# A change to a kernel

A Trainium2 kernel in Tile. Each change is traced through the code before it is run; then its result is given, and at the end why.

## The inputs

From the reference program:

~~~python
kernel_name = 'mk_adj_preln_d2_adj_64_8a1050'
~~~

The reference program's inputs, by name, type and shape:

~~~text
x: float32 [4096, 64]
adj: float32 [4096, 4096]
L0_gnn_weight: float32 [64, 64]
L0_gnn_bias: float32 [64]
L1_gnn_weight: float32 [64, 64]
L1_gnn_bias: float32 [64]
~~~

## The kernel

This version passes the check below. Parts that the changes do not touch are left out, as marked.

~~~python
import math
from contextlib import ExitStack
import numpy as np
import concourse.bass as bass
import concourse.tile as tile
from concourse import mybir
from concourse.masks import make_identity, make_lower_triangular
from concourse._compat import with_exitstack
F32 = mybir.dt.float32
BF16 = mybir.dt.bfloat16
F8 = mybir.dt.float8e4
AF = mybir.ActivationFunctionType
ALU = mybir.AluOpType
AX = mybir.AxisListType
PSUM = bass.MemoryType.PSUM
P = 128
LN_EPS = 1e-5
MIN_NORM = 1e-15
DEG_MIN = 1e-8
MAX_NEIGH = 100.0
CLIP2 = 2.0 * math.atanh(float(np.float32(1.0 - 1e-5)))
HALF_CLIP2 = float(np.float32(CLIP2 / 2.0))
CLIP2 = 2.0 * HALF_CLIP2
U_MIN = 2e-4
U_SLOPE = 2.0 * (2.0 / 3.0 - 8.0 / 15.0 * U_MIN)
Y_MIN = 2.0 ** -24
B_MIN = 1e-7
LN_SHIFT = 34
LN2 = math.log(2.0)
BIG = 128.0
W_SHIFT = 26
# ... lines 32 to 34 left out
QB = 8
GRP = 16
CAND = 24
ELL = 8
EXTRA = 8
TAILW = CAND - ELL + EXTRA
SUB = 40
REST = 64
TB = 2
MAXT = 3
ROW1 = 4096.0
NH = 2
W8_SHIFT = 14
ONE = 14
LD = 3
DIG = 5
CNT0 = 288
MAX_DEG = 30
TANH_LOW = 0.09
TANH_C = [-1 / 3, 2 / 15, -17 / 315, 62 / 2835, -1382 / 155925, 21844 / 6081075]
TANH_TOP = 20.0
# ... lines 56 to 66 left out
):
    nc = tc.nc
    N, D = x.shape
    NB = N // P
    SB = 4
    SW = SB * P
    NS = NB // SB
    DA = D + 2
    x_v = x.rearrange("(b p) c -> p b c", p=P)
    out_v = out.rearrange("(b p) c -> p b c", p=P)
    const = ctx.enter_context(tc.tile_pool(name="const", bufs=1))
    maskp = ctx.enter_context(tc.tile_pool(name="mask", bufs=1))
    vp = ctx.enter_context(tc.tile_pool(name="vp", bufs=1, space=bass.MemoryType.DRAM))
    nc.scalar.preload_act_table_set("natural_log_exp_and_others")
    ident = const.tile([P, P], F32, name="ident")
    make_identity(nc, ident)
    ones = const.tile([P, P], F32, name="ones")
    nc.vector.memset(ones, 1.0)
    shp_c = const.tile([P, 1], F32, name="shp_c")
    nc.vector.memset(shp_c, 0.5 * LN_SHIFT * LN2)
    shm_c = const.tile([P, 1], F32, name="shm_c")
    nc.vector.memset(shm_c, -0.5 * LN_SHIFT * LN2)
    low_c = const.tile([P, 1], F32, name="low_c")
    nc.vector.memset(low_c, U_SLOPE * U_MIN)
    one_deg = const.tile([P, D + 3], BF16, name="one_deg")
    nc.vector.memset(one_deg, 0.0)
    nc.vector.memset(one_deg[:, D + 2 : D + 3], 1.0)
    ident_b = const.tile([P, P], BF16, name="ident_b")
    nc.vector.tensor_copy(ident_b, ident)
    w0_sb = const.tile([D, D], F32, name="w0_sb")
    nc.scalar.dma_start(out=w0_sb, in_=w0)
    w1_sb = const.tile([D, D], F32, name="w1_sb")
    nc.scalar.dma_start(out=w1_sb, in_=w1)
    b0_sb = const.tile([P, D], F32, name="b0_sb")
    nc.scalar.dma_start(out=b0_sb, in_=b0.partition_broadcast(P))
    b1_sb = const.tile([P, D], F32, name="b1_sb")
    nc.scalar.dma_start(out=b1_sb, in_=b1.partition_broadcast(P))
    def cols(t, n=D):
        return t.unsqueeze(2).to_broadcast([t.shape[0], t.shape[1], n])
    def layernorm_relu(pool, xin, h, sq):
        mean = pool.tile([P, NB], F32, name="ln_mean")
        ve = pool.tile([P, NB], F32, name="ln_ve")
        r = pool.tile([P, NB], F32, name="ln_r")
        t = pool.tile([P, NB], F32, name="ln_t")
# ... lines 111 to 123 left out
    masks = [maskp.tile([P, NB, SW], F8, name=f"mask{s}") for s in range(NS)]
    v_dram = vp.tile([N, D], F32, name="v_dram")
    with ExitStack() as l0:
        keep = l0.enter_context(tc.tile_pool(name="keep", bufs=1))
        hb = keep.tile([P, NB, DA + 1], F32, name="hb")
        lhs = keep.tile([DA, N], F32, name="lhs")
        bv = keep.tile([P, NB], F32, name="bv")
        ab = keep.tile([P, NB], F32, name="ab")
        rb = keep.tile([P, NB], F32, name="rb")
        sg = keep.tile([P, NB], F32, name="sg")
        nsg = keep.tile([P, NB], F32, name="nsg")
        kap = keep.tile([P, NB], F32, name="kap")
        with tc.tile_pool(name="prep", bufs=1) as prep, tc.tile_pool(
            name="prep_ps", bufs=2, space=PSUM
        ) as pps:
            xin = prep.tile([P, NB, D], F32, name="xin")
            nc.sync.dma_start(out=xin, in_=x_v)
            h = prep.tile([P, NB, D], F32, name="h")
            sq = prep.tile([P, NB, D], F32, name="sq")
            x2 = prep.tile([P, NB], F32, name="x2")
# ... lines 144 to 159 left out
            for g in range(NS):
                tp = pps.tile([P, SW], F32, name="tp")
# ... lines 162 to 164 left out
        adjp = l0.enter_context(tc.tile_pool(name="adjp", bufs=4))
        work = l0.enter_context(tc.tile_pool(name="work", bufs=4))
        work3 = l0.enter_context(tc.tile_pool(name="work3", bufs=3))
        work2 = l0.enter_context(tc.tile_pool(name="work2", bufs=2))
        side = l0.enter_context(tc.tile_pool(name="side", bufs=2))
        fin = l0.enter_context(tc.tile_pool(name="fin", bufs=1))
        ps_u = l0.enter_context(tc.tile_pool(name="ps_u", bufs=2, space=PSUM))
        ps_a = l0.enter_context(tc.tile_pool(name="ps_a", bufs=2, space=PSUM))
        ps_g = l0.enter_context(tc.tile_pool(name="ps_g", bufs=2, space=PSUM))
        ps_m = l0.enter_context(tc.tile_pool(name="ps_m", bufs=2, space=PSUM))
        def group(s):
            hb2 = fin.tile([P, SB, DA], F32, name="hb2")
# ... lines 177 to 180 left out
            tp = ps_m.tile([P, SW], F32, name="mi")
            for k in range(SB):
                nc.tensor.transpose(tp[0:DA, bass.ts(k, P)], hb2[:, k, :], ident)
            rhs = side.tile([DA, SW], F32, name="rhs")
            nc.scalar.copy(rhs, tp[0:DA, :])
            sp = ps_m.tile([P, SW], F32, name="mi")
            for k in range(SB):
                dg = fin.tile([P, P], F32, name="dg")
                b = s * SB + k
                nc.vector.tensor_scalar(dg, ident, sg[:, b : b + 1], None, ALU.mult)
                nc.tensor.matmul(sp[:, bass.ts(k, P)], lhsT=ones, rhs=dg, start=True, stop=True)
            sgb = side.tile([P, SW], BF16, name="sgb")
            nc.scalar.copy(sgb, sp)
            return {
                "rhs": rhs,
                "sgb": sgb,
                "g": ps_g.tile([P, SW], F32, name="g"),
            }
        def load(s, j):
            a_sb = adjp.tile([P, SB, P], F32, name="a_sb")
            nc.sync.dma_start(
                out=a_sb,
                in_=adj[bass.ts(s, SW), bass.ts(j, P)].rearrange("(b p) f -> p b f", p=P),
            )
            return a_sb
        def distance(t):
            j, gr = t["j"], t["gr"]
            u_ps = ps_u.tile([P, SW], F32, name="u_ps")
# ... lines 209 to 211 left out
            t["u"] = u = work.tile([P, SW], F32, name="u")
            t["q"] = q = work3.tile([P, SW], F32, name="q")
            t["d"] = d = work3.tile([P, SW], F32, name="d")
            t["r"] = r = work.tile([P, SW], F32, name="r")
# ... lines 216 to 222 left out
        def sum_roots(t):
            nc.gpsimd.tensor_tensor(t["u"], t["u"], t["q"], ALU.add)
        def arcsinh(t):
            nc.scalar.activation(t["u"], t["u"], AF.Ln, bias=1.0, scale=2.0)
        def clip(t):
            j, u, q = t["j"], t["u"], t["q"]
            nc.vector.tensor_scalar(
                q, t["gr"]["sgb"], nsg[:, j : j + 1], HALF_CLIP2, ALU.mult, ALU.add
            )
            nc.vector.scalar_tensor_tensor(u, u, CLIP2, q, ALU.min, ALU.max)
        def weigh_edges(t):
            nc.gpsimd.tensor_tensor(t["r"], t["u"], t["r"], ALU.mult)
            nc.gpsimd.tensor_tensor(t["r"], t["r"], t["d"], ALU.add)
        def transpose(t):
            a_ps = ps_a.tile([P, SW], BF16, name="a_ps")
            upper = t["a"].bitcast(BF16)
            for k in range(SB):
                nc.tensor.transpose(a_ps[:, bass.ts(k, P)], upper[:, k, 1 : 2 * P : 2], ident_b)
            nc.scalar.activation(masks[t["s"]][:, t["j"], :], a_ps, AF.Copy, saturate=False)
        def aggregate(t):
            s, j, r = t["s"], t["j"], t["r"]
            at = masks[s][:, j, :]
            g = t["gr"]["g"][0 : DA + 1, :]
            nc.tensor.matmul(g, lhsT=one_deg, rhs=at, start=(j == 0), stop=False)
            nc.vector.tensor_tensor(r, at, r, ALU.mult)
            nc.tensor.matmul(g, lhsT=hb[:, j, :], rhs=r, start=False, stop=(j == NB - 1))
        def finish(s, gr):
            bs = bass.ts(s, SB)
            gs = fin.tile([DA + 1, SW], F32, name="gs")
            nc.scalar.copy(gs, gr["g"][0 : DA + 1, :])
            gp = ps_m.tile([P, SW], F32, name="mi")
# ... lines 254 to 256 left out
            gc = fin.tile([P, SB, DA + 1], F32, name="gc")
            nc.vector.tensor_copy(gc, gpv)
            kd = fin.tile([P, SB], F32, name="kd")
            av = fin.tile([P, SB], F32, name="av")
            dt = fin.tile([P, SB], F32, name="dt")
            tmp = fin.tile([P, SB, D], F32, name="tmp")
# ... lines 263 to 280 left out
            tp = ps_m.tile([P, SW], F32, name="mi")
            for k in range(SB):
                nc.tensor.transpose(tp[0:D, bass.ts(k, P)], tmp[:, k, :], ident)
            at = fin.tile([DA + 1, SW], F32, name="gs")
            nc.scalar.copy(at[0:D, :], tp[0:D, :])
            tr = ps_m.tile([P, SW], F32, name="mi")
# ... lines 287 to 326 left out
    l1 = ctx.enter_context(tc.tile_pool(name="l1", bufs=1))
    x1 = l1.tile([P, NB, D], F32, name="x1")
    sup = l1.tile([P, NB, 2 * D], BF16, name="sup")
    sup3 = l1.tile([P, NB, D], BF16, name="sup3")
    tri_f = l1.tile([P, P], F32, name="tri_f")
    make_lower_triangular(nc, tri_f, val=1.0, diag=False)
    nc.vector.scalar_tensor_tensor(tri_f, ident, -BIG, tri_f, ALU.mult, ALU.add)
    before = l1.tile([P, P], BF16, name="before")
    nc.vector.tensor_copy(before, tri_f)
    rest = l1.tile([P, P], BF16, name="rest")
    nc.vector.tensor_scalar(rest, tri_f, -1.0, 1.0, ALU.mult, ALU.add)
    w_c = l1.tile([P, 1], F32, name="w_c")
    nc.vector.memset(w_c, -(BIG + W_SHIFT) * LN2)
    pair = l1.tile([P, D], F32, name="pair")
    nc.vector.tensor_tensor(pair, ident[:, 0:D], ident[:, D : 2 * D], ALU.add)
    rows = l1.tile([P, NB], mybir.dt.int32, name="rows")
    nc.gpsimd.iota(rows, pattern=[[P, NB]], base=0, channel_multiplier=1)
    with tc.tile_pool(name="mid", bufs=1) as mid, tc.tile_pool(name="mid2", bufs=2) as mid2, tc.tile_pool(
        name="mid_ps", bufs=2, space=PSUM
    ) as mps:
        nc.sync.dma_start(out=x1, in_=x_v)
        h = mid.tile([P, NB, D], F32, name="h1")
        sq = mid.tile([P, NB, D], F32, name="sq1")
        vn = mid.tile([P, NB], F32, name="vn")
        th = mid.tile([P, NB], F32, name="th")
        v_all = mid.tile([P, NB, D], F32, name="v_all")
# ... lines 353 to 369 left out
        for g in range(NS):
            bs = bass.ts(g, SB)
            tp = mps.tile([P, SW], F32, name="tp1")
            for k in range(SB):
                nc.tensor.transpose(tp[0:D, bass.ts(k, P)], h[:, g * SB + k, :], ident)
            ht = mid2.tile([D, SW], F32, name="ht")
            nc.scalar.copy(ht, tp[0:D, :])
            sp = mps.tile([P, SB, D], F32, name="sp1")
            for k in range(SB):
                nc.tensor.matmul(
                    sp[:, k, :], lhsT=ht[:, bass.ts(k, P)], rhs=w1_sb, start=True, stop=True
                )
            res = mid2.tile([P, SB, D], F32, name="res")
            nc.vector.tensor_copy(res, sp)
            parts = [sup[:, bs, 0:D], sup[:, bs, D : 2 * D], sup3[:, bs, :]]
            for n, part in enumerate(parts):
# ... lines 386 to 389 left out
    wk = ctx.enter_context(tc.tile_pool(name="wk", bufs=8))
    fk = ctx.enter_context(tc.tile_pool(name="fk", bufs=2))
    def write(s, o_ps, pool):
        bs = bass.ts(s, SB)
        ot = fk.tile([P, SW], F32, name="ot")
        nc.scalar.mul(ot, o_ps, 2.0**W_SHIFT)
        rp = pool.tile([P, SW], F32, name=f"t{s % 4}")
# ... lines 397 to 401 left out
        o_sb = fk.tile([P, SB, D], F32, name="o_sb")
        nc.vector.tensor_tensor(o_sb, rpv, x1[:, bs, :], ALU.add)
        nc.sync.dma_start(out=out_v[:, bs, :], in_=o_sb)
    for half in range(2):
        with tc.tile_pool(name=f"ps_t{half}", bufs=1, space=PSUM) as ps_t, tc.tile_pool(
            name=f"ps_o{half}", bufs=1, space=PSUM
        ) as ps_o:
            groups = range(half * 4, half * 4 + 4)
            t_ps = {s: ps_t.tile([P, SW], F32, name=f"t{s % 4}") for s in groups}
            o_ps = {s: ps_o.tile([P, SW], F32, name=f"o{s % 4}") for s in groups}
            def gather(j, ws):
                for s, w in ws.items():
                    nc.tensor.matmul(
# ... lines 415 to 425 left out
            with tc.manual_schedule():
                prev = None
                for j in reversed(range(NB)):
# ... lines 429 to 437 left out
                    if prev is not None:
                        gather(*prev)
                    ws = {}
                    for s in groups:
                        ws[s] = wk.tile([P, SW], BF16, name="w")
# ... lines 443 to 453 left out
                    prev = (j, ws)
                gather(*prev)
            for s in groups:
                write(s, o_ps[s], ps_t)
@with_exitstack
def kernel_body(
# ... lines 460 to 468 left out
):
    nc = tc.nc
    N, D = x.shape
    NB = N // P
    NQ = NB // QB
    QR = QB * P
    DT = D + 1
    JH = NB // NH
    HC = N // NH
    NG = N // GRP
    GB = P // GRP
    NSL = 2 * ELL + MAXT * TB
    SB = 4
    SW = SB * P
# ... lines 483 to 485 left out
    def nodes(v, b, n):
        h, j = divmod(b, JH)
        return v[:, h, j : j + n, :]
    dram = ctx.enter_context(tc.tile_pool(name="dram", bufs=1, space=bass.MemoryType.DRAM))
    tab_d = dram.tile([N, DT], F32, name="tab_d")
    hp_d = dram.tile([P, NB, 3 * DT], BF16, name="hp_d")
    tl_d = [dram.tile([QB, P, TAILW], F32, name=f"tl_d{q}") for q in range(NQ)]
    ta_d = [dram.tile([P, SUB], F32, name=f"ta_d{q}") for q in range(NQ)]
    flag_d = dram.tile([1, 1], I32, name="flag_d")
    tab_v = tab_d.rearrange("(p b) c -> p b c", b=NB)
    with ExitStack() as fast:
        fast.enter_context(tc.block(name="lists", schedule_with_timeline_sim=True))
        const = fast.enter_context(tc.tile_pool(name="const", bufs=1))
        maskp = fast.enter_context(tc.tile_pool(name="mask", bufs=1))
        nc.scalar.preload_act_table_set("natural_log_exp_and_others")
        ident = const.tile([P, P], F32, name="ident")
        make_identity(nc, ident)
        ident_b = const.tile([P, P], BF16, name="ident_b")
        nc.vector.tensor_copy(ident_b, ident)
        shp_c = const.tile([P, 1], F32, name="shp_c")
        nc.vector.memset(shp_c, 0.5 * LN_SHIFT * LN2)
        shm_c = const.tile([P, 1], F32, name="shm_c")
        nc.vector.memset(shm_c, -0.5 * LN_SHIFT * LN2)
        w_c = const.tile([P, 1], F32, name="w_c")
        nc.vector.memset(w_c, (W8_SHIFT + 1) * LN2)
        b0_sb = const.tile([P, D], F32, name="b0_sb")
        nc.scalar.dma_start(out=b0_sb, in_=b0.partition_broadcast(P))
        b1_sb = const.tile([P, D], F32, name="b1_sb")
        nc.scalar.dma_start(out=b1_sb, in_=b1.partition_broadcast(P))
        w0_sb = const.tile([D, D], F32, name="w0_sb")
        nc.scalar.dma_start(out=w0_sb, in_=w0)
        w1_sb = const.tile([D, D], F32, name="w1_sb")
        nc.scalar.dma_start(out=w1_sb, in_=w1)
        w1n_sb = const.tile([D, D], F32, name="w1n_sb")
        nc.vector.tensor_scalar(w1n_sb, w1_sb, -1.0, None, ALU.mult)
        tri = const.tile([P, P], BF16, name="tri")
        ones_b = const.tile([P, P], BF16, name="ones_b")
        nc.vector.memset(ones_b, 1.0)
        last = const.tile([P, P], F8W, name="last")
        part_i = const.tile([P, 1], I32, name="part_i")
        nc.gpsimd.iota(part_i, pattern=[[0, 1]], base=0, channel_multiplier=1)
        grp_i = const.tile([P, 1], I32, name="grp_i")
        nc.vector.tensor_scalar(grp_i, part_i, GB - 1, None, ALU.bitwise_and)
        grp = const.tile([P, 1], F32, name="grp")
        nc.vector.tensor_copy(grp, grp_i)
        col8_i = const.tile([P, GB], I32, name="col8_i")
        nc.gpsimd.iota(col8_i, pattern=[[1, GB]], base=0, channel_multiplier=0)
        gm = const.tile([P, GB], F32, name="gm")
        nc.vector.tensor_scalar(gm, col8_i, grp, None, ALU.is_equal)
        pw_i = const.tile([P, 1], I32, name="pw_i")
# ... lines 536 to 538 left out
        pk = const.tile([P, 2, 32], BF16, name="pk")
        nc.vector.memset(pk, 0.0)
        nc.vector.tensor_scalar(pk[:, 0, 0:GB], gm, pw_i.bitcast(F32), None, ALU.mult)
        gn = const.tile([1, CNT0 + NH * 32], BF16, name="gn")
        ones_r = const.tile([1, P], BF16, name="ones_r")
        nc.vector.memset(ones_r, 1.0)
        ones_c = const.tile([P, 1], F32, name="ones_c")
        nc.vector.memset(ones_c, 1.0)
        row_b = const.tile([P, 1], F32, name="row_b")
        nc.vector.tensor_copy(row_b, part_i)
        nc.vector.tensor_scalar(row_b, row_b, ROW1, ROW1 - NG, ALU.mult, ALU.add)
        row128 = const.tile([P, P], BF16, name="row128")
        full = const.tile([P, NQ, 6], F32, name="full")
        nc.vector.memset(full, 0.0)
        bv = const.tile([P, NB], F32, name="bv")
        kap = const.tile([P, NB], F32, name="kap")
        srb = const.tile([P, NB], F32, name="srb")
        deg = const.tile([P, NB], F32, name="deg")
        ell_v = const.tile([P, NB, ELL], F32, name="ell_v")
        ell_i = const.tile([P, NB, ELL], I32, name="ell_i")
        tail_i = const.tile([P, NB, TB], I32, name="tail_i")
        tail_r = const.tile([P, NB, TB], F32, name="tail_r")
        acc = const.tile([P, NB, D], F32, name="acc")
        def cols(t, n=D):
            return t.unsqueeze(2).to_broadcast([t.shape[0], t.shape[1], n])
        def layernorm_relu(pool, xin, h, sq):
            nb = xin.shape[1]
            mean = pool.tile([P, nb], F32, name="ln_mean")
            ve = pool.tile([P, nb], F32, name="ln_ve")
            r = pool.tile([P, nb], F32, name="ln_r")
            t = pool.tile([P, nb], F32, name="ln_t")
# ... lines 570 to 582 left out
        def tanh_over(pool, s):
            rn, n, th, p = (pool.tile(list(s.shape), F32, name=f"th_{k}") for k in "rntp")
# ... lines 585 to 607 left out
        masks = [maskp.tile([P, NB, QR], F8W, name=f"mask{q}") for q in range(NQ)]
        adjp = fast.enter_context(tc.tile_pool(name="adjp", bufs=1))
        room = adjp.tile([P, LD * HC], F32, name="room")
        lst = fast.enter_context(tc.tile_pool(name="lst", bufs=1))
        prep = fast.enter_context(tc.tile_pool(name="prep", bufs=2))
# ... lines 613 to 623 left out
        f_i = late2[:, NG : NG + 32].bitcast(I32)
        nc.gpsimd.iota(f_i, pattern=[[1, 32]], base=0, channel_multiplier=0)
        pf_i = late2[:, NG + 32 : NG + 33].bitcast(I32)
        pf = late2[:, NG + 33 : NG + 34]
        nc.vector.tensor_scalar(pf_i, part_i, 31, None, ALU.bitwise_and)
        nc.vector.tensor_copy(pf, pf_i)
        pd_i = late2[:, NG + 34 : NG + 35].bitcast(I32)
        nc.vector.tensor_scalar(pd_i, part_i, 5, None, ALU.logical_shift_right)
        nc.vector.tensor_scalar(pd_i, pd_i, DIG, 127 + ONE, ALU.mult, ALU.add)
        nc.vector.tensor_scalar(pd_i, pd_i, 23, None, ALU.logical_shift_left)
        f_e = late2[:, NG + 64 : NG + 96]
        nc.vector.tensor_scalar(f_e, f_i, pf, None, ALU.is_equal)
        nc.vector.tensor_scalar(pk[:, 1, :], f_e, pd_i.bitcast(F32), None, ALU.mult)
        row_i = late2[:, 2 * NG : 2 * NG + P].bitcast(I32)
        nc.gpsimd.iota(row_i, pattern=[[1, P]], base=1, channel_multiplier=0)
        nc.vector.tensor_copy(row128, row_i)
        tri_f = late2[:, 2 * NG + P : 2 * NG + 2 * P]
        make_lower_triangular(nc, tri_f, val=1.0, diag=True)
        nc.vector.tensor_copy(tri, tri_f)
        nc.vector.tensor_scalar(
            last,
            ident[:, P - 1 : P].to_broadcast([P, P]),
            2.0 ** (W8_SHIFT + 1),
            None,
            ALU.mult,
            saturate=False,
        )
        late = masks[NQ - 1].bitcast(F32).rearrange("p b c -> p (b c)")
        def part(at, n):
            return late[:, at : at + NB * n].rearrange("p (b c) -> p b c", c=n)
        xin = part(0, D)
        tab = part(NB * D, DT)
        sq = part(NB * (D + DT), D)
        halves = [slice(n * JH, (n + 1) * JH) for n in range(NH)]
        for n, bs in enumerate(halves):
            nc.sync.dma_start(out=xin[:, bs], in_=x_v[:, n])
        for bs in halves:
            h, sqh = tab[:, bs, 1:DT], sq[:, bs]
            x2, ab, sg = (prep.tile([P, JH], F32, name=n) for n in ("x2", "ab", "sg"))
            layernorm_relu(prep, xin[:, bs], h, sqh)
            nc.scalar.activation(sqh, h, AF.Square)
            nc.vector.tensor_reduce(x2, sqh, AX.X, ALU.add)
            nc.vector.tensor_scalar(bv[:, bs], x2, -1.0, 1.0, ALU.mult, ALU.add)
            nc.vector.tensor_scalar(ab, bv[:, bs], -1.0, None, ALU.mult)
            nc.vector.scalar_tensor_tensor(ab, bv[:, bs], B_MIN, ab, ALU.max, ALU.max)
            nc.vector.reciprocal(ab, ab)
            nc.vector.tensor_scalar(sg, bv[:, bs], 0.0, 2.0, ALU.is_ge, ALU.mult)
            nc.vector.scalar_tensor_tensor(srb[:, bs], sg, -1.0, ab, ALU.add, ALU.mult)
            nc.vector.tensor_copy(tab[:, bs, 0], srb[:, bs])
            nc.gpsimd.dma_start(out=tab_v[:, bs], in_=tab[:, bs])
        def expanded():
            nc.vector.tensor_scalar(kap, bv, MIN_NORM, 0.5, ALU.max, ALU.mult)
            hp = masks[NQ - 2].bitcast(BF16).rearrange("p b c -> p (b c)")[:, 0 : NB * 3 * DT]
            hp = hp.rearrange("p (b n c) -> p b n c", n=3, c=DT)
            for n in range(3):
                nc.vector.tensor_copy(hp[:, :, n, :], tab)
                if n < 2:
                    nc.vector.tensor_tensor(tab, tab, hp[:, :, n, :], ALU.subtract)
            nc.sync.dma_start(out=hp_d, in_=hp.rearrange("p b n c -> p b (n c)"))
        def start_out():
            nc.scalar.copy(acc, b1_sb.unsqueeze(1).to_broadcast([P, NB, D]))
        gp = fast.enter_context(tc.tile_pool(name="gp", bufs=2))
        blk = fast.enter_context(tc.tile_pool(name="blk", bufs=1))
        blk2 = fast.enter_context(tc.tile_pool(name="blk2", bufs=2))
        yp = fast.enter_context(tc.tile_pool(name="yp", bufs=3))
        mid = fast.enter_context(tc.tile_pool(name="mid", bufs=1))
        ps_a = fast.enter_context(tc.tile_pool(name="ps_a", bufs=2, space=PSUM))
        ps_w = fast.enter_context(tc.tile_pool(name="ps_w", bufs=2, space=PSUM))
        ps_t = fast.enter_context(tc.tile_pool(name="ps_t", bufs=1, space=PSUM))
        ps_o = fast.enter_context(tc.tile_pool(name="ps_o", bufs=1, space=PSUM))
        ps_s = fast.enter_context(tc.tile_pool(name="ps_s", bufs=1, space=PSUM))
        ps_m = fast.enter_context(tc.tile_pool(name="ps_m", bufs=1, space=PSUM))
        EARLY = {"middle":30,"search":30,"fetch_words":30,"tail_rows":30,"differ":30,"weigh":30,"total":30,"total_tail":30,"ell_lists":30,"tail_split":20,"tail_first":20,"tail_second":20,"gather":30,"fetch":30}
        st = {}
        groups = [(0, 8), (8, 8), (16, 8), (24, 6), (30, 2)]
        sums = [(0, 16, (0, 1)), (16, 7, (2,)), (23, 6, (3,)), (29, 3, (4,))]
        def bf(at, n):
            return room[:, at : at + n // 2].bitcast(BF16)
        W3 = 3 * D
        sup, o = [], 0
        for c, (_, nb, _) in enumerate(sums):
            n = nb + (c == len(sums) - 1)
            sup.append(bf(o, n * W3).rearrange("p (b c) -> p b c", c=W3))
            o += n * W3 // 2
        hx = []
        for _ in range(2):
            hx.append((room[:, o : o + QB * DT], room[:, o + QB * DT : o + QB * DT + SW]))
            o += QB * DT + SW
        ht_w = room[0:D, o : o + SW + P]
        o += SW + P
        ht_first = room[0:D, o : o + P]
        ones_f = room[D : D + 1, o : o + P]
        ht_shift = room[0:D, o + P : o + 2 * P + 1]
        assert o + 2 * P < LD * HC
        def load(rb, h, n):
            k = (NH * rb + h) % LD
            a_sb = room[:, k * HC : (k + 1) * HC]
            if n == 0:
                for m in range(2):
                    nc.sync.dma_start(
                        out=a_sb[:, bass.ts(m, HC // 2)],
                        in_=adj_v[rb // JH, rb % JH, :, h * HC + m * HC // 2 : h * HC + (m + 1) * HC // 2],
                    )
            a_ps = ps_a.tile([P, QB, P], BF16, name="a_ps")
            upper = a_sb.bitcast(BF16)
            for k in range(QB):
                e = 2 * (QB * n + k) + 1
                nc.tensor.transpose(a_ps[:, k, :], upper[:, e : 2 * HC : 2 * JH], ident_b)
            q, b = divmod(rb, QB)
            j0 = h * JH + n * QB
            nc.scalar.activation(
                masks[q][:, j0 : j0 + QB, bass.ts(b, P)],
                a_ps,
                AF.Copy,
                scale=2.0**-ONE,
                saturate=False,
            )
        def pack(rb, h, n):
            q, b = divmod(rb, QB)
            if h == 0 and n == 0:
                st["words", rb] = ps_w.tile([P, SW], F32, name="words")
                nc.tensor.matmul(
                    st["words", rb][:, 0 : CNT0 + 32 * NH],
                    lhsT=ones_r,
                    rhs=gn,
                    start=True,
                    stop=True,
                )
            words = st["words", rb]
            for j in range(h * JH + n * QB, h * JH + n * QB + QB):
                w = words[:, j * GB : j * GB + 32]
                w = bass.AP(
                    w.tensor, w.offset, [w.ap[0], [CNT0 + 32 * h - j * GB, 2], [1, 32]]
                )
                nc.tensor.matmul(
                    w,
                    lhsT=masks[q][:, j, bass.ts(b, P)],
                    rhs=pk,
                    start=False,
                    stop=True,
                    skip_group_check=True,
                )
        def fetch_words(rb):
            st["wsb", rb] = lst.tile([P, NG], F32, name="wsb")
            nc.scalar.copy(st["wsb", rb], st["words", rb][:, 0:NG])
            if rb % 2 == 0:
                st["cn", rb // 2] = lst.tile([P, 2, NH * 32], F32, name="cn")
            nc.scalar.copy(
                st["cn", rb // 2][:, rb % 2, :], st["words", rb][:, CNT0 : CNT0 + 32 * NH]
            )
        def counts(rb):
            cn = st["cn", rb // 2].bitcast(I32).rearrange("p r (h f) -> p (r h) f", h=NH)
            dg = lst.tile([P, 2 * NH, P // 32, 32], I32, name="dg")
            for d in range(P // 32):
# ... lines 778 to 780 left out
            db = st["db", rb // 2] = lst.tile([P, 2 * NH, P], BF16, name="db")
# ... lines 782 to 788 left out
        def seeds(rb):
            q, b = divmod(rb, QB)
            db = st["db", rb // 2]
            rp = ps_t.tile([P, NH, 2, P], BF16, name="t")
            for r in range(2):
                for h in range(NH):
                    nc.tensor.transpose(rp[:, h, r, :], db[:, r * NH + h, :], ident_b)
            rt = lst.tile([P, NH, 2 * P], BF16, name="rt")
            nc.scalar.copy(rt, rp.rearrange("p h r i -> p h (r i)"))
            t = ps_t.tile([P, NH, 2 * P], F32, name="t")
# ... lines 799 to 806 left out
        def search(rb):
            q, b = divmod(rb, QB)
            if b == 0:
                st["cand", q] = lst.tile([P, QB, CAND], F32, name="cand")
            src = st["wsb", rb]
            for r in range(CAND // 8):
                top = st["cand", q][:, b, r * 8 : r * 8 + 8]
                nc.vector.max(out=top, in_=src)
                if r < CAND // 8 - 1:
                    nc.vector.match_replace(
                        out=src, in_to_replace=top, in_values=src, imm_value=0.0
                    )
        def ell_lists(rb, nb):
            q, b = divmod(rb, QB)
            w = st["cand", q][:, b : b + nb, 0:ELL]
            r2 = slice(rb, rb + nb)
            ci = lst.tile([P, 4, ELL], I32, name="ci4")[:, 0:nb]
            e = lst.tile([P, 4, ELL], I32, name="e4")[:, 0:nb]
            kk = lst.tile([P, 4, ELL], F32, name="kk4")[:, 0:nb]
            t = lst.tile([P, 4, ELL], F32, name="t4")[:, 0:nb]
# ... lines 827 to 833 left out
        def tail_split(q):
            cand = st["cand", q]
            fl = full[:, q, :]
            bs = bass.ts(q, QB)
            nc.vector.tensor_reduce(fl[:, 0:1], cand[:, :, CAND - 1], AX.X, ALU.max)
            nc.vector.tensor_scalar(fl[:, 0:1], fl[:, 0:1], 1.0 / NG, None, ALU.mult)
            NC = QB * CAND
            scr = blk.tile([P, NSL, DT], F32, name="d").rearrange("p s c -> p (s c)")
# ... lines 842 to 865 left out
            ex = lst.tile([P, QB, EXTRA], F32, name="ex")
# ... lines 867 to 871 left out
            tl = lst.tile([P, QB, TAILW], F32, name="tl")
            NL = CAND - ELL
# ... lines 874 to 880 left out
        def tail_first(q):
            ti = lst.tile([P, 8 * TAILW], F32, name="tl")
# ... lines 883 to 885 left out
            ta = lst.tile([P, SUB], F32, name="ta")
# ... lines 887 to 894 left out
            tac = lst.tile([P, 4, SUB // 4], F32, name="tac")
            nc.vector.tensor_copy(tac, ta.rearrange("p (m k) -> p k m", k=4))
            nc.sync.dma_start(out=ta_d[q], in_=tac.rearrange("p k m -> p (k m)"))
        def tail_second(q):
            M = SUB // 4
            GW = P // 8
            tb_i = lst.tile([4 * QB, GW * M], F32, name="tb_i")
# ... lines 902 to 907 left out
            tb = lst.tile([4 * QB, REST], F32, name="tb")
# ... lines 909 to 916 left out
            lt = lst.tile([32, REST], F32, name="lt")
            nc.vector.transpose(lt, tb)
            lv = lt.rearrange("p (s t n b) -> p s n b t", s=2, t=TB, n=2)
            li = lst.tile([P, QB, TB], I32, name="li")
# ... lines 921 to 928 left out
        def fetch(u):
            rb = u["ell"]
            hi = blk2.tile([P, 2, DT], F32, name="hi")
            u["hi"] = hi[:, :, 1:DT]
            nc.scalar.dma_start(out=hi, in_=tab_v[:, rb : rb + 2, :])
            if u["tail"]:
                t0, nt = u["tail"]
                u["mr"] = blk.tile([P, MAXT * TB, P], F32, name="mr")
# ... lines 937 to 941 left out
        def gather(u):
            rb = u["ell"]
            g = u["g"] = gp.tile([P, NSL, DT], F32, name="g")
# ... lines 945 to 956 left out
        def tail_rows(u):
# ... lines 958 to 961 left out
            oh = u["oh"] = blk.tile([P, MAXT * TB, P], BF16, name="oh")
# ... lines 963 to 971 left out
            mp = ps_m.tile([P, MAXT * TB, P], BF16, name="mi")
# ... lines 973 to 976 left out
            sel = u["sel"] = ps_s.tile([P, MAXT * TB, DT], F32, name="sel")
# ... lines 978 to 987 left out
        def differ(u):
            g, rb, ns = u["g"], u["ell"], u["ns"]
            d = u["d"] = blk.tile([P, NSL, DT], F32, name="d")
# ... lines 991 to 996 left out
            w = u["w"] = blk.tile([P, NSL], F32, name="w")
# ... lines 998 to 1009 left out
            rj = u["rj"] = blk.tile([P, NSL], F32, name="rj")
            wn = w[:, 0:ns]
            nc.scalar.activation(rj[:, 0:ns], wn, AF.Abs)
            s1 = u["s1"] = blk.tile([P, NSL], F32, name="s1")
            s2 = u["s2"] = blk.tile([P, NSL], F32, name="s2")
# ... lines 1015 to 1019 left out
        def weigh(u, stage):
            d, ns = u["d"], u["ns"]
            if stage == 0:
                for n in ("u", "q_", "r", "dd"):
                    u[n] = blk.tile([P, NSL], F32, name=n)
# ... lines 1025 to 1041 left out
            else:
                nc.vector.scalar_tensor_tensor(uu, uu, CLIP2, s2, ALU.min, ALU.max)
                nc.vector.tensor_tensor(r, uu, r, ALU.mult)
                nc.vector.scalar_tensor_tensor(r, dd, U_SLOPE * U_MIN, r, ALU.add, ALU.add)
                nc.vector.tensor_tensor(r, r, rj, ALU.mult)
        def total(u):
            d, rb, ns, r = (u[k] for k in ("d", "ell", "ns", "r"))
            q, b = divmod(rb, QB)
            if b == 0:
                st["y", q] = yp.tile([P, QB, DT], F32, name="y")
            if ns > E2:
                t0, nt = u["tail"]
                mr = u["mr"]
                for k in range(nt * TB):
                    nc.scalar.activation(
                        mr[:, k, :], u["oh"][:, k, :], AF.Copy, scale=r[:, E2 + k : E2 + k + 1]
                    )
                ag = u["ag"] = ps_s.tile([P, MAXT * TB, DT], F32, name="sel")
                for k in range(nt * TB):
                    nc.tensor.matmul(
                        ag[:, k // TB, :], lhsT=mr[:, k, :], rhs=d[:, E2 + k, :],
                        start=(k % TB == 0), stop=(k % TB == TB - 1),
                    )
            re = r[:, 0:E2]
            nc.vector.scalar_tensor_tensor(
                re, ell_v[:, rb : rb + 2].rearrange("p b s -> p (b s)"), 0.0, re,
                ALU.is_gt, ALU.mult,
            )
            nc.vector.tensor_tensor(d[:, 0:E2], d[:, 0:E2], cols(re, DT), ALU.mult)
            sv = d[:, 0:E2].rearrange("p (b s) c -> p b s c", b=2)
            for n in (4, 2, 1):
                dst = sv[:, :, 0:n] if n > 1 else st["y", q][:, b : b + 2, :].unsqueeze(2)
                nc.vector.tensor_tensor(dst, sv[:, :, 0:n], sv[:, :, n : 2 * n], ALU.add)
        def total_tail(u):
            if u["tail"]:
                t0, nt = u["tail"]
                q, b = divmod(t0, QB)
                y = st["y", q][:, b : b + nt, :]
                nc.vector.tensor_tensor(y, y, u["ag"][:, 0:nt], ALU.add)
        def transposed(src, ht):
            n = src.shape[1]
            tp = ps_o.tile([P, SW], F32, name="o")
            for k in range(n):
                nc.tensor.transpose(tp[0:D, bass.ts(k, P)], src[:, k, :], ident)
            nc.scalar.copy(ht[:, 0 : n * P], tp[0:D, 0 : n * P])
        def middle(m, stage):
            b0, nb = groups[m]
            bs = slice(b0, b0 + nb)
            y = st["y", b0 // QB][:, b0 % QB : b0 % QB + nb, :]
            v = y[:, :, 0:D]
            hq, xq = (
                t[:, 0 : nb * D].rearrange("p (b c) -> p b c", b=nb) for t in hx[m % 2]
            )
            if stage == 0:
                if m == 0:
                    nc.vector.memset(ones_f, 1.0)
                hi = hx[m % 2][0][:, 0 : nb * DT].rearrange("p (b c) -> p b c", b=nb)
                nc.sync.dma_start(out=hi, in_=tab_v[:, bs, :])
                hi = hi[:, :, 1:DT]
                nc.sync.dma_start(out=xq, in_=nodes(x_v, b0, nb))
                kd = mid.tile([P, QB], F32, name="kd")[:, 0:nb]
                ka = mid.tile([P, QB], F32, name="ka")[:, 0:nb]
                nc.vector.tensor_scalar(kd, deg[:, bs], DEG_MIN, None, ALU.max)
                nc.vector.reciprocal(kd, kd)
                nc.vector.tensor_tensor(kd, kd, kap[:, bs], ALU.mult)
                nc.vector.tensor_tensor(ka, kd, bv[:, bs], ALU.mult)
                nc.vector.tensor_tensor(kd, kd, y[:, :, D], ALU.mult)
                nc.vector.tensor_tensor(v, v, cols(ka), ALU.mult)
                nc.vector.tensor_tensor(hi, hi, cols(kd), ALU.mult)
                nc.vector.tensor_tensor(v, v, hi, ALU.subtract)
            elif stage == 1:
                ht = hx[m % 2][0][0:D, :]
                sp = st["sp", m] = ps_t.tile([P, QB, D], F32, name="t")
                nc.tensor.matmul(
                    sp[:, 0:nb, :],
                    lhsT=ones_f,
                    rhs=b0_sb[D : D + 1].unsqueeze(1).to_broadcast([1, nb, D]),
                    start=True,
                    stop=True,
                )
                for g in range(0, nb, SB):
                    n = min(SB, nb - g)
                    transposed(v[:, g : g + n, :], ht)
                    for k in range(n):
                        nc.tensor.matmul(
                            sp[:, g + k, :], lhsT=ht[:, bass.ts(k, P)], rhs=w0_sb,
                            start=False, stop=True, skip_group_check=True,
                        )
            elif stage == 2:
                vn = mid.tile([P, QB], F32, name="vn")[:, 0:nb]
                sp = st["sp", m][:, 0:nb, :]
                nc.scalar.activation(hq, sp, AF.Square)
                nc.vector.tensor_reduce(vn, hq, AX.X, ALU.add)
                th = tanh_over(mid, vn)
                nc.vector.tensor_tensor(v, sp, cols(th), ALU.mult)
                nc.vector.tensor_tensor(xq, xq, v, ALU.add)
                layernorm_relu(mid, xq, v, hq)
                nc.vector.tensor_tensor(acc[:, bs, :], acc[:, bs, :], xq, ALU.add)
            else:
                c = [m in s[2] for s in sums].index(True)
                for g in range(0, nb, SB):
                    n = min(SB, nb - g)
                    ht = ht_w
                    transposed(v[:, g : g + n, :], ht[:, P:])
                    h, j = divmod(b0 + g, JH)
                    todo = [
                        (b0 + g + k, ht[:, bass.ts(k, P)], ht[:, bass.ts(k + 1, P)])
                        for k in range(n)
                        if j + k
                    ]
                    if j == 0:
                        nc.scalar.copy(ht_first, ht[:, P : 2 * P])
                        if h == 0:
                            nc.vector.memset(ht_shift[:, 0:1], 0.0)
                    if j + n == JH:
                        if h:
                            nc.scalar.copy(ht_shift[:, 0:1], ht_shift[:, P : P + 1])
                        nc.scalar.copy(ht_shift[:, 1:], ht[:, n * P : (n + 1) * P])
                        todo.append((b0 + g + n, ht_shift[:, 0:P], ht_first))
                        if h:
                            todo.append((NB + 1, ht_shift[:, 1:], None))
                    sp = ps_t.tile([P, 6, D], F32, name="t")
                    for k, (_, one, two) in enumerate(todo):
                        nc.tensor.matmul(
                            sp[:, k, :], lhsT=one, rhs=w1_sb, start=True, stop=two is None
                        )
                        if two is not None:
                            nc.tensor.matmul(
                                sp[:, k, :], lhsT=two, rhs=w1n_sb, start=False, stop=True
                            )
                    if b0 + g + n < NB:
                        nc.scalar.copy(ht[:, 0:P], ht[:, n * P : (n + 1) * P])
                    nt = len(todo)
                    at0 = todo[0][0] - 1 - sums[c][0]
                    dst = sup[c][:, at0 : at0 + nt, :]
                    left = sp[:, 0:nt, :]
                    res = hx[m % 2][0][:, 0 : nt * D].rearrange("p (b c) -> p b c", c=D)
                    for k in range(3):
                        part = dst[:, :, k * D : k * D + D]
                        nc.scalar.copy(part, left)
                        if k < 2:
                            nc.vector.tensor_tensor(res, left, part, ALU.subtract)
                        left = res
        def step(q, j):
            m = masks[q].bitcast(I16).rearrange("p (h j) i -> p h j i", h=NH)
            nc.vector.tensor_tensor(m[:, :, j, :], m[:, :, j, :], m[:, :, j - 1 if j else JH - 1, :], ALU.add)
        def collect(c, p, n):
# ... lines 1189 to 1191 left out
            o = ps_a.tile([P, 2, 2 * P], F32, name="a_ps")
# ... lines 1193 to 1204 left out
                    )
            ab = acc[:, p * QB + 2 * n : p * QB + 2 * n + 2, :]
            if pool:
                ev = (lst if n % 2 else blk).tile([P, 2, W3], F32, name="dg" if n % 2 else "mr")
                nc.scalar.activation(ev, o[:, :, 0:W3], AF.Copy, scale=2.0**-W8_SHIFT)
                for k in range(3):
                    nc.gpsimd.tensor_tensor(ab, ab, ev[:, :, k * D : k * D + D], ALU.add)
                return
            red = lst.tile([P, 2, D], F32, name="wsb")
            nc.vector.tensor_reduce(
                red, o[:, :, 0:W3].rearrange("p k (n c) -> p k c n", n=3), AX.X, ALU.add
            )
            a = ab.rearrange("p k c -> p (k c)")
            nc.vector.scalar_tensor_tensor(
                a, red.rearrange("p k c -> p (k c)"), 2.0**-W8_SHIFT, a, ALU.mult, ALU.add
            )
        def write(p, n):
            b = p * QB + n * SB
            nc.sync.dma_start(out=nodes(out_v, b, SB), in_=acc[:, b : b + SB, :])
        plan = []
        def at(when, fn, *args):
            plan.append((when, len(plan), fn, args))
        T0, TLOAD = 6.0, 7.0
        at(50.0, expanded)
        at(100.0, start_out)
        TLOADED = T0 + TLOAD * NB
        def loaded(rb):
            return T0 + TLOAD * (rb + 1)
        for rb in range(NB):
            for n in range(4):
                t = T0 + TLOAD * (rb + n / 4)
                at(t, load, rb, n // 2, n % 2)
                at(t + TLOAD / 4 * 1.3, pack, rb, n // 2, n % 2)
            at(loaded(rb) + 1.0, fetch_words, rb)
            at(loaded(rb) + 2.0, search, rb)
            if rb % 2:
                at(loaded(rb) + 5.5, counts, rb - 1)
                at(loaded(rb) + 8.0, seeds, rb - 1)
                nl = 2 if rb < QB else 4
                if (rb + 1) % nl == 0:
                    at(loaded(rb) + 5.0, ell_lists, rb + 1 - nl, nl)
        for q in range(NQ):
            t = loaded(q * QB + QB - 1) + 6.0
            at(t, tail_split, q)
            at(t + 12.0, tail_first, q)
            at(t + 20.0, tail_second, q)
        tails = {4: (0, 3), 5: (3, 3), 6: (6, 2)}
        for q in range(1, NQ):
            for n, (b, m) in enumerate(((0, 3), (3, 3), (6, 2))):
                tails[4 + 3 * q + n] = (q * QB + b, m)
        units = [{"ell": 2 * n, "tail": tails.get(n)} for n in range(NB // 2)]
        t = 46.0
        u_fetch = 0.0
        SH = 6.0
        ready, todo = {}, []
        for n, u in enumerate(units):
            lists = u["ell"] + 2 if u["ell"] < QB else (u["ell"] // 4 + 1) * 4
            start = max(t, loaded(lists - 1) + 6.0)
            took = 1.26 * (E2 + (u["tail"][1] * TB if u["tail"] else 0))
            t = start + took
            at(u_fetch, fetch, u)
            at(start, gather, u)
            z = start + SH
            u_fetch = z + 3.0
            at(z, tail_rows, u)
            at(z + 1.0, differ, u)
            at(z + 4.0, weigh, u, 0)
            at(z + 5.0, weigh, u, 1)
            at(z + 6.0, weigh, u, 2)
            at(z + 7.0, total, u)
            at(z + 8.0, total_tail, u)
            for k, (m, z0) in enumerate(todo):
                at(max(z, TLOADED + 4.0 + 12.0 * m) + z0, middle, m, k % 4)
            todo = []
            for m, (g0, nb) in enumerate(groups):
                if u["tail"] and m not in ready and g0 + nb <= sum(u["tail"]):
                    todo += [(m, z0) for z0 in (1.5, 4.5, 5.5, 7.5)]
                    ready[m] = t + 30.0
        for k, (m, z0) in enumerate(todo):
            at(z + 9.0 + z0, middle, m, k % 4)
        made = {}
        for p in range(NQ):
            t = loaded(p * QB + QB - 1) + 12.0
            for j in range(JH - 1):
                at(t, step, p, j)
                t += 3.0
            made[p] = t + 2.0
        pairs = sorted(
            (max([ready[m] for m in sums[c][2]] + [made[p]]), c, p)
            for c in range(len(sums))
            for p in range(NQ)
        )
        t = TLOADED
        left = {p: len(sums) for p in range(NQ)}
        for when, c, p in pairs:
            t = max(t, when)
            left[p] -= 1
            for n in range(QB // 2):
                at(t, collect, c, p, n)
                t += max(1.0, 0.2 * sums[c][1])
                if left[p] == 0 and n % 2:
                    at(t, write, p, n // 2)
        base = tc.cur_priority
        for when, _, fn, args in sorted(plan, key=lambda e: e[:2]):
            early = EARLY.get(fn.__name__, 0.0)
            tc.cur_priority = base + int(1000 * max(when - early, 0.0))
            fn(*args)
        tc.cur_priority = base + 1000000
        fm = mid.tile([P, 1], F32, name="fm")
        nc.vector.tensor_reduce(fm, full, AX.XY, ALU.max)
        nc.vector.tensor_scalar(fm, fm, 1.0, None, ALU.is_ge)
        fp = ps_m.tile([P, 1], F32, name="mi")
        nc.tensor.matmul(fp[0:1, :], lhsT=fm, rhs=ones_c, start=True, stop=True)
        fi = mid.tile([1, 1], I32, name="fi")
        nc.vector.tensor_copy(fi, fp[0:1, :])
        nc.sync.dma_start(out=flag_d, in_=fi)
    full_lists = nc.values_load(flag_d[0:1, 0:1])
    with tc.If(full_lists > 0):
        dense_path(tc, x, adj, w0, b0, w1, b1, out)
_INS = ["x", "adj", "L0_gnn_weight", "L0_gnn_bias", "L1_gnn_weight", "L1_gnn_bias"]
def kernel(**inputs):
    import concourse.bacc as _bacc
    from concourse.bass_utils import run_bass_kernel_spmd as _run
    nc = _bacc.Bacc("TRN2", target_bir_lowering=False, num_devices=1)
    arrays, args = {}, []
    for name in _INS:
        a = np.ascontiguousarray(inputs[name])
        arrays[f"in_{name}"] = a
        args.append(
            nc.dram_tensor(f"in_{name}", a.shape, mybir.dt.from_np(a.dtype), kind="ExternalInput").ap()
        )
    args.append(nc.dram_tensor("out_0", (4096, 64), F32, kind="ExternalOutput").ap())
    with tile.TileContext(nc) as tc:
        kernel_body(tc, *args)
    r = _run(nc, [arrays], core_ids=[0])
    return r.results[0]["out_0"]
~~~

## The check

Each version is built for the chip and then run in the instruction-level simulator with its race detector on. The run must end, and the outputs must be finite and agree with the reference within bounds. A version can fail by a data race, a semaphore race, a deadlock, NaN or inf, wrong values, a read of memory that it has not written, or a refusal by the build. The simulator fills memory that was never written with NaN and refuses most reads of bytes that still belong to an earlier tile. Tile gives a tile its slot at its first write; tiles of one tag take their slots in the order in which the code first writes them, while other ready work may be reordered; a deadlock over slots is found when the kernel is built.

## Change 1, to the kernel above

~~~diff
--- before.py
+++ after.py
@@ -693,7 +693,7 @@
         ps_o = fast.enter_context(tc.tile_pool(name="ps_o", bufs=1, space=PSUM))
         ps_s = fast.enter_context(tc.tile_pool(name="ps_s", bufs=1, space=PSUM))
         ps_m = fast.enter_context(tc.tile_pool(name="ps_m", bufs=1, space=PSUM))
-        EARLY = {"middle":30,"search":30,"fetch_words":30,"tail_rows":30,"differ":30,"weigh":30,"total":30,"total_tail":30,"ell_lists":30,"tail_split":20,"tail_first":20,"tail_second":20,"gather":30,"fetch":30}
+        EARLY = {"middle":30,"search":30,"fetch_words":30,"tail_rows":30,"differ":45,"weigh":45,"total":45,"total_tail":45,"ell_lists":30,"tail_split":30,"tail_first":30,"tail_second":30,"gather":30,"fetch":30}
         st = {}
         groups = [(0, 8), (8, 8), (16, 8), (24, 6), (30, 2)]
         sums = [(0, 16, (0, 1)), (16, 7, (2,)), (23, 6, (3,)), (29, 3, (4,))]
@@ -1111,7 +1111,7 @@
                 nc.vector.tensor_tensor(v, v, hi, ALU.subtract)
             elif stage == 1:
                 ht = hx[m % 2][0][0:D, :]
-                sp = st["sp", m] = ps_t.tile([P, QB, D], F32, name="t")
+                sp = st["sp", m] = ps_w.tile([P, QB, D], F32, name="words")
                 nc.tensor.matmul(
                     sp[:, 0:nb, :],
                     lhsT=ones_f,
@@ -1274,7 +1274,7 @@
             at(z + 7.0, total, u)
             at(z + 8.0, total_tail, u)
             for k, (m, z0) in enumerate(todo):
-                at(max(z, TLOADED + 4.0 + 12.0 * m) + z0, middle, m, k % 4)
+                at(max(z, TLOADED + 4.0 + 12.0 * m) + z0 - 10.0, middle, m, k % 4)
             todo = []
             for m, (g0, nb) in enumerate(groups):
                 if u["tail"] and m not in ready and g0 + nb <= sum(u["tail"]):
@@ -1297,7 +1297,7 @@
         t = TLOADED
         left = {p: len(sums) for p in range(NQ)}
         for when, c, p in pairs:
-            t = max(t, when)
+            t = max(t, when + 20)
             left[p] -= 1
             for n in range(QB // 2):
                 at(t, collect, c, p, n)
~~~

### Trace

1. Hunks in order.
 - EARLY: `differ`, `weigh`, `total`, `total_tail` go 30 to 45, and the three `tail_*` entries 20 to 30. No buffer changes.
 - `middle` stage 1: `sp` moves from `ps_t` tag "t" (bufs=1) to `ps_w` tag "words" (bufs=2).
 - `middle` inside the unit loop is planned 10 earlier. This touches `room` (hx, sup, ht_w), y, acc, deg.
 - `collect` is planned from `when + 20`. This touches tags "a_ps", "mr", "dg", "wsb" and acc.

2. EARLY: does it reorder writes before their readers? The plan is emitted by `sorted(plan, key=lambda e: e[:2])`, that is by `when`; `early` enters only `tc.cur_priority`. Dependencies and tag order follow emission, so `differ` still follows `tail_rows`. Only priority moves.

3. PSUM size: [P, 8, 64] F32 is 2048 bytes, one bank, equal to `words` [P, 512]. Banks are 2+2+1+1+1+1 = 8, unchanged.

4. "words" order. TLOADED = 6+7·32 = 230. `pack(31,0,0)` is at 223+2.275 = 225.3 and allocates words 31; its last write is at 230.5; `fetch_words(31)` is at 231. `fetch_words(30)` is at 224.

5. Times of middle 0. Taking E2 as 2·ELL = 16 (its definition is left out), units without a tail take 20.16, three-row tails 27.72, two-row tails 25.2. Starts: u0 46, u1 66.16, u2 86.32, u3 106.48, u4 126.64, u5 154.36, u6 182.08, u7 207.28. So z7 = 213.28, below 234. Middle 0 lands at 225.5, 228.5, 229.5 and 231.5, formerly ten later.

6. Can `sp` of m=0 at 228.5 destroy live words? The third tile takes words 30's slot, whose last reader was emitted at 224. Words 31, still receiving packs, holds the other slot. `sp` of m=1 comes after words 31's fetch, when that slot is free too. No later `words` tile is queued behind an `sp`.

7. Accumulation in the new bank: the bias matmul has `start=True` over `sp[:, 0:nb, :]`, and later matmuls use `start=False` on those columns. The Trainium skill says on its PSUM page that such a first matmul clears the bits of its whole bank; nothing else lives in that bank, so the sums stand.

8. Stage 0 at 225.5 now precedes `load(31,1,0)` at 226.5 and `load(31,1,1)` at 228.25. Does a load overwrite hx? HC = 2048. Load (31,1) has k = 63 % 3 = 0, columns 0..2047. The sup parts take 1536+672+576+384 = 3168, so hx[0] is 3168..4199, in slots 1 and 2. Slot 1 was last read by load (30,1,1) at 221.25; slot 2 by (31,0,1) at 224.75. `ones_f` at 5872..5999 is in slot 2 too. All those reads precede 225.5.

9. Stage 3 writes sup[0], columns 0..1535, in slot 0, at 231.5, after 228.25. The margin is small but positive. ht_w (5232..5871) and ht_shift are in slot 2, already free.

10. Does any middle now precede the data it reads? A group joins `todo` after unit n and is emitted in unit n+1, with z at least 25.2 later. Stage 0 is then at least z_n + 25.2 − 8.5 = z_n + 16.7, past `total_tail` at z_n + 8. For m=0, z6+8 = 196.08. m=1: z10 = 293.92, stage 0 at 285.4, after u9's 276.72. m=2: 366.06; m=3: 421.5 against u14's 410.28. m=4 keeps z+9+z0, about 440.5. The hx users m=0,2,4 and 1,3 stay in order, as does the carry in ht_w.

11. `deg` has its writer in left-out lines. If `seeds` writes it, rows 0..7 are long done at 225.5, and the last seeds at 238 precedes m=1. `acc` is started at 100 and `kap` at 50.

12. "t" loses a holder: stage 3's `sp` at 231.5 precedes `seeds(30)` at 238, and its reads finish inside the stage.

13. Collect order: c=0 starts at 317.92+20 = 337.92; m=1 stage 3 ended at 291.4. c=3 starts no earlier than 499.2, while m=4 ends at 446.5. Later collects see complete sup and masks; the earliest `write` follows the last collect of its blocks.

14. Slot cycle through "mr"? `fetch(13)` at 352.36 precedes `total(12)` at 356.36, so an `ev` near 340 waits for `total(12)`, and one near 360 for `total(13)`. Middle 2's add to acc may wait for such a collect. Does `total(13)` wait for middle 2? It needs g, d, r, `ell_v`, oh, the mr that `fetch(13)` took, the "sel" slot and y3, whose slot comes from y0, finished with middle 0. No edge returns. The `pool` condition is left out; either branch gives this answer.

15. Forecast: no fault found. The riskiest access is stage 0 into `room` ahead of the last load, closed by `k = (NH * rb + h) % LD` giving slot 0 while hx begins at 3168. Remaining doubt lies in left-out lines and scheduler slots.

Verdict before the run: it passes the check (chance of passing: 86 in 100).

### Result

The version passed the check.

## Why change 1 passed

A near version read memory that it had not written, or went out of bounds:

~~~text
RuntimeError: Attempt to read data for sbuf tensor y_6445 (id: 452) accessed memory that's potentially conflicting with
  - y_1101 (line 1051, id: 105)
~~~

From that version to this one:

~~~diff
--- before.py
+++ after.py
@@ -694,5 +694,5 @@
         ps_s = fast.enter_context(tc.tile_pool(name="ps_s", bufs=1, space=PSUM))
         ps_m = fast.enter_context(tc.tile_pool(name="ps_m", bufs=1, space=PSUM))
-        EARLY = {"middle":30,"search":30,"fetch_words":30,"tail_rows":30,"differ":30,"weigh":30,"total":30,"total_tail":30,"ell_lists":30,"tail_split":30,"tail_first":30,"tail_second":30,"gather":30,"fetch":30}
+        EARLY = {"middle":30,"search":30,"fetch_words":30,"tail_rows":30,"differ":45,"weigh":45,"total":45,"total_tail":45,"ell_lists":30,"tail_split":30,"tail_first":30,"tail_second":30,"gather":30,"fetch":30}
         st = {}
         groups = [(0, 8), (8, 8), (16, 8), (24, 6), (30, 2)]
@@ -1275,5 +1275,5 @@
             at(z + 8.0, total_tail, u)
             for k, (m, z0) in enumerate(todo):
-                at(max(z, TLOADED + 4.0 + 12.0 * m) + z0 - 30.0, middle, m, k % 4)
+                at(max(z, TLOADED + 4.0 + 12.0 * m) + z0 - 10.0, middle, m, k % 4)
             todo = []
             for m, (g0, nb) in enumerate(groups):
@@ -1298,5 +1298,5 @@
         left = {p: len(sums) for p in range(NQ)}
         for when, c, p in pairs:
-            t = max(t, when)
+            t = max(t, when + 20)
             left[p] -= 1
             for n in range(QB // 2):
~~~

`plan` is emitted by `sorted(plan, key=lambda e: e[:2])`, and in straight code Tile does not make a read of a tile wait for a write traced after it (a rule of the code and of Tile). So the danger is `middle` stage 0 reading `y` before `total` has written it. Pool `yp` has three slots and four tiles, so the fourth, for blocks 24 to 31, reuses the first one's bytes.

The line that keeps it right is `+ z0 - 10.0`. Taking `E2` as 16, z14 = 402.28 and z15 = 430.0. `middle(3, 0)` comes at 421.5, after `total` of unit 14 at 409.28 and `total_tail` at 410.28.

With `- 30.0` it comes at 401.5, before both. Columns 4 and 5 of that tile, blocks 28 and 29, are then unwritten and still hold the first tile's bytes. The message names two `y` tiles, `y_6445` and `y_1101`, which fits. No reading line is printed, but `middle` is the only reader of `y` that the differing lines move, and of the moved groups only group 3 reads the fourth tile. Groups 1 and 2 would also have read before their last `total_tail` (265.42 against 276.72, 346.06 against 357.36), giving incomplete sums; no message shows that. `EARLY` changes priority only, and the collect delay does not touch `y`.

On a chip. No chip run of this version is shown, and a pass in the simulator leaves that open.

The trace in hindsight. Step 10 decided it: it set stage 0 at z_n + 16.7 against `total_tail` at z_n + 8, and 421.5 against 410.28 for group 3, which is the order the near version broke. The closing choice of riskiest access, `room` ahead of the last load, is not what the near version's message reports; that was `y`. The near version broke the order in `room` too, though no message shows it: its `middle(0, 2)` at 209.5 reads `xq` after `load(29, 0, 0)` at 209 has overwritten part of it, and `sup[0]`, written at 211.5, is overwritten by `load(30, 0, 0)` at 216. Step 5 takes `E2` as 16, which the operands of `re` in `total` bear out (two blocks of `ELL`); steps 11 and 14 rest on left-out lines for `deg` and `pool`. The pass settles the slot cycle over "mr", when the kernel is built, and, for the simulator, the order of `deg`.

To carry over. When a planned time of a reader is shifted in a kernel that emits work sorted by time, recompute for every group whether the reader still follows the last writer of each part of the tile, above all for a tile that reuses a slot.
